# A change to a kernel

A Trainium2 kernel in raw Bass. Each change is traced through the code before it is run; then its result is given, and at the end why.

## The inputs

The reference program's inputs, by name, type and shape:

~~~text
x: float32 [32, 128, 32, 32]
L0_conv_gamma: float32 [128]
L0_conv_beta: float32 [128]
L0_conv_w_in: float32 [256, 128]
L0_conv_b_in: float32 [256]
L0_conv_w_ih: float32 [512, 256]
L0_conv_b_ih: float32 [512]
L0_conv_w_hh: float32 [512, 512]
L0_conv_b_hh: float32 [512]
L0_conv_w_out: float32 [128, 512]
L0_conv_b_out: float32 [128]
L0_ffn_router_w: float32 [128, 8]
L0_ffn_router_b: float32 [8]
L0_ffn_expert_w: float32 [8, 128, 128]
L0_ffn_expert_b: float32 [8, 128]
L1_conv_kernel: float32 [128, 9, 1, 128]
L1_conv_bias: float32 [128]
L1_ffn_W: float32 [128, 128]
L1_ffn_V: float32 [128, 128]
L1_ffn_gamma: float32 [128]
L1_ffn_beta: float32 [128]
~~~

## The kernel

This version passes the check below. Parts that the changes do not touch are left out, as marked.

~~~python
import concourse.bass as bass
from concourse import mybir
from contextlib import ExitStack
F32R = mybir.dt.float32r
F32 = mybir.dt.float32
BF16 = mybir.dt.bfloat16
U32 = mybir.dt.uint32
ALU = mybir.AluOpType
ACT = mybir.ActivationFunctionType
B, C, HH, WW = 32, 128, 32, 32
L = HH * WW
STEPS = 4
TOK = STEPS * B
GROUPS = L // STEPS
PER_ROW = WW // STEPS
IMGS = B // PER_ROW
RIN, RH = 256, 512
KI, KH = RIN // 128, RH // 128
# ... lines 19 to 25 stand in the diff
    pairs = (GROUPS + max(LAG.values()) + 1) // 2
    kind = [(stages_in(2 * p), stages_in(2 * p + 1), stages_in(2 * p + 2)) for p in range(pairs)]
    out = []
    for p in range(pairs):
        if out and kind[p] == kind[out[-1][0]]:
# ... lines 31 to 34 left out
def metaformer(nc, x, w_inT, b_in, w_ihT, b_ih, w_hhT, b_hh, w_outT, b_out, gamma0, beta0,
               router_w, router_b, expert_w, expert_b, conv_w, conv_b, ffn_w, ffn_vT, gamma1, beta1,
               lt_rows, out):
    ctx = ExitStack()
    with ctx:
        def sb(name, shape, dt=F32):
            return ctx.enter_context(nc.sbuf_tensor(name, shape, dt))
        def sem(name):
            return ctx.enter_context(nc.semaphore(name))
        X = sb("X", [128, B, L])
        XR = sb("XR", [128, 2, L])
        CI = sb("CI", [128, 2, B, WW])
        Y = sb("Y", [128, B, WW])
        WHH = sb("WHH", [128, KH, RH])
        WIH = sb("WIH", [128, KI, RH])
        WIN = sb("WIN", [128, RIN])
        WINS = sb("WINS", [128, RIN])
# ... lines 52 to 58 stand in the diff
        EB = sb("EB", [NE, C])
        RB = sb("RB", [128, NE])
        BIN = sb("BIN", [128, KI])
        ZB = sb("ZB", [128, KI])
        BOUT = sb("BOUT", [128, 1])
        CB = sb("CB", [128, 1])
        G0, B0, G1, B1 = (sb(n, [128, 1]) for n in ("G0", "B0", "G1", "B1"))
        BX = sb("BX", [3 * KH, 128], BF16)
        SEL = sb("SEL", [3 * KH, KH * B], BF16)
        IDRW = sb("IDRW", [128, 128 + NE])
        IDN, RWC = IDRW[:, 0:128], IDRW[:, 128:128 + NE]
        STX = sb("STX", [128, 2, 4, 6])
        MVX = sb("MVX", [128, 4, 4, 2])
        VX, MX0, RX, NX = (sb(n, [128, 4, 4]) for n in ("VX", "MX0", "RX", "NX"))
        IOTA = sb("IOTA", [128, NE])
        NHALF = sb("NHALF", [128, 4])
        WXS = sb("WXS", [128, GROUPS // 2, 6])
# ... lines 76 to 79 left out
        SC0, SH0, SC1, SH1, TMP0, TMP1 = (sb(n, [128, 1]) for n in ("SC0", "SH0", "SC1", "SH1", "TMP0", "TMP1"))
        XIN = sb("XIN", [128, 2, TOK])
        TH = sb("TH", [128, KI, TOK])
        INP = sb("INP", [128, 2, KI, TOK])
        HTOK = sb("HTOK", [128, 128])
        H = sb("H", [128, 2, KH, STEPS, B])
        TC = sb("TC", [128, TOK])
        TCH, TCL = (sb(n, [128, TOK], F32R) for n in ("TCH", "TCL"))
        ACC = sb("ACC", [128, C])
# ... lines 89 to 97 stand in the diff
        GB = sb("GB", [128, NE])
        GT = sb("GT", [NE, TOK])
        LG = sb("LG", [128, NE])
        MX = sb("MX", [128, 8])
        IX = sb("IX", [128, 8], U32)
# ... lines 103 to 108 left out
        bank = [ctx.enter_context(nc.psum_tensor(f"bank{i}", [128, 512], F32)) for i in range(8)]
        bPRE = bank[0:2]
        EPS_BANKS = [bank[2], bank[3]]
        bZ, bC, bT, bM = bank[4], bank[5], bank[6], bank[7]
        WXSF = WXS[:, :, :].rearrange("p t s -> p (t s)")
        BRA = WXSF[0:1, 0:RH]
        BRB = INP[0:1, :, :, :].rearrange("p a k n -> p (a k n)")
        BHI = WXSF[0:1, 512:768].bitcast(BF16)
        BMID = XIN[0:1, :, :].rearrange("p a n -> p (a n)").bitcast(BF16)
# ... lines 118 to 128 stand in the diff
        b3_ld = sem("b3_ld")
        consts = sem("consts")
        pool_own, dve_own = sem("pool_own"), sem("dve_own")
        (tin_ps, mvx_ready, rx_ready, xt_ready, tout_ps, x_ready, norm_done, ewc_ps, ewc_sb, mv0_ready, r0_ready, zb_ps, sh0_ready,
         zb_ready, ys_zero, fwt_ps, fwt_sb) = (sem(n) for n in (
             "tin_ps", "mvx_ready", "rx_ready", "xt_ready", "tout_ps", "x_ready", "norm_done", "ewc_ps", "ewc_sb", "mv0_ready", "r0_ready",
             "zb_ps", "sh0_ready", "zb_ready", "ys_zero", "fwt_ps", "fwt_sb"))
        b_split, b_rows = sem("b_split"), sem("b_rows")
        (xin_ready, z_ps, th_ready, inp_ready, pre_ready, tanh_done, ht_ps, h_sb, o_ps, tc_ready, t1_ps, moe_ps,
         mv1_ready, r1_ready, mx_ready, e_ready, g_ready, gt_ps, gt_sb, acc_ps, acc_sb, comb_done, mv2_ready,
         r2_ready, xlt_ready, t23_ps, xl_sb, cc_ready, conv_ps, y_ready, t3c_ready, t4_ps, mv3_ready, r3_ready,
         l_tok, t5_ps, lc_sb, wx_ps, wxs, spilled, xr_ld) = (sem(n) for n in (
             "xin_ready", "z_ps", "th_ready", "inp_ready", "pre_ready", "tanh_done", "ht_ps", "h_sb", "o_ps", "tc_ready", "t1_ps",
             "moe_ps", "mv1_ready", "r1_ready", "mx_ready", "e_ready", "g_ready", "gt_ps", "gt_sb",
             "acc_ps", "acc_sb", "comb_done", "mv2_ready", "r2_ready", "xlt_ready", "t23_ps", "xl_sb", "cc_ready",
             "conv_ps", "y_ready", "t3c_ready", "t4_ps", "mv3_ready", "r3_ready", "l_tok", "t5_ps", "lc_sb",
             "wx_ps", "wxs", "spilled", "xr_ld"))
        (mv4_ready, r4_ready, fws_ready, fwst_ps, fwst_sb, lr_ld, wx2_ps, pre2, y2, added, stored) = (
# ... lines 147 to 152 stand in the diff
        SEGS = segments()
# ... lines 154 to 160 stand in the diff
        W_LD = 16 * len(weights)
        sp_waits, pool_waits, dve_waits = sem("sp_waits"), sem("pool_waits"), sem("dve_waits")
        def wait_first(eng, s, value, count):
            eng.wait_ge(s, value)
            eng.sem_inc(count, 1)
        block = ctx.enter_context(nc.Block())
        def run(body):
            def over(eng):
                for p0, n in SEGS:
# ... lines 170 to 174 left out
                    else:
                        with eng.Fori(p0, p0 + n) as p:
                            pair(p, 2 * p0)
            return over
        CHUNKS = B * L // 512
        def skewed(eng, first, second, lag):
            for t in range(8):
                first(t, t % 4)
                if t >= lag:
                    second(t - lag, (t - lag) % 4)
            with eng.Fori(2, CHUNKS // 4) as k:
                for u in range(4):
                    first(k * 4 + u, u)
                    second(k * 4 + (u - lag), (u - lag) % 4)
            for t in range(CHUNKS - lag, CHUNKS):
                second(t, t % 4)
        @block.sync
        def _(sp):
            def x_chunk(k, u, first=False):
                if not first:
                    wait_first(sp, tin_ps, (k - 1) * 4 + u + 1, sp_waits)
                sp.dma_start(XS[:, u, :], x[bass.ds((k & 15) * 2 + u // 2, 1), :, 512 * (u % 2):512 * (u % 2) + 512
                                            ].rearrange("b c l -> (b c) l")).then_inc(x_ld[u], 16)
            for u in range(4):
                x_chunk(0, u, first=True)
# ... lines 200 to 205 stand in the diff
                wait_first(sp, xr_ld, 16 * r, sp_waits)
                sp.dma_start(xr_row(r), x_row(r)).then_inc(xr_ld, 16)
            def xr_row(r):
                return XR[:, bass.ds(r & 1, 1), :].rearrange("p a (b w) -> p (a b) w", b=B)
            def x_row(r):
                return x[:, :, bass.ds(some_row(r) * WW, WW)].rearrange("b c w -> c b w")
            def row(r, between=None):
                for u in range(PER_ROW):
                    wait_first(sp, lc_sb, PER_ROW * r + u + 1, sp_waits)
                    sp.dma_start(lt_rows[bass.ds(some_row(r), 1), :, u * TOK:(u + 1) * TOK].rearrange("r c n -> (r c) n"),
                                 LC[:, :]).then_inc(spilled, 16)
                    if u == 6 and between:
                        between()
            def lr_load(r):
                wait_first(sp, lr_ld, 16 * r, sp_waits)
                sp.dma_start(XR[:, bass.ds(r & 1, 1), :].rearrange("p a n -> p (a n)"),
                             lt_rows[bass.ds(some_row(r), 1), :, :].rearrange("r c n -> (r c) n")).then_inc(lr_ld, 16)
            def next_x(r):
                wait_first(sp, tc_ready, PER_ROW * (r + 2), sp_waits)
                xr_load(r + 3)
            def first_lt():
                wait_first(sp, tc_ready, GROUPS, sp_waits)
                lr_load(0)
                lr_load(1)
            wait_first(sp, tout_ps, CHUNKS, sp_waits)
            for r in range(3):
                if r == 2:
                    wait_first(sp, tc_ready, PER_ROW, sp_waits)
# ... lines 234 to 239 left out
            wait_first(sp, spilled, 16 * GROUPS, sp_waits)
            def four_rows(q, loads):
                for u in range(loads):
                    wait_first(sp, wx2_ps, 16 * q + 4 * u + 4, sp_waits)
                    lr_load(q * 4 + u + 2)
                wait_first(sp, added, 8 * q + 8, sp_waits)
                sp.dma_start(out[:, :, bass.ds((q & 7) * 4 * WW, 4 * WW)].rearrange("b c l -> c b l"),
                             X[:, :, bass.ds((q & 7) * 4 * WW, 4 * WW)]).then_inc(stored, 16)
            with sp.Fori(0, HH // 4 - 1) as q:
                four_rows(q, 4)
            four_rows(HH // 4 - 1, 2)
            wait_first(sp, stored, 16 * (HH // 4), sp_waits)
        @block.gpsimd
        def _(pool):
            own = [0]
            def link(ins):
                own[0] += 1
                ins.then_inc(pool_own, 1)
                pool.wait_ge(pool_own, own[0])
            link(nc.gpsimd.memset(IDN, 0.0))
            nc.gpsimd.affine_select(out=IDN, in_=IDN, compare_op=ALU.not_equal, fill=1.0, base=0,
                                    pattern=[[-1, 128]], channel_multiplier=1).then_inc(consts, 1)
            pool.wait_ge(consts, 1)
            nc.gpsimd.tensor_scalar(CEN[:, :], IDN, -1.0 / C, None, ALU.add).then_inc(consts, 1)
            for e in range(NE):
                nc.gpsimd.memset(IOTA[:, e:e + 1], float(e)).then_inc(consts, 1)
            link(nc.gpsimd.memset(SEL[:, :], 1.0))
            link(nc.gpsimd.affine_select(out=SEL[:, :], in_=SEL[:, :], compare_op=ALU.is_ge, fill=0.0, base=0,
# ... lines 268 to 287 stand in the diff
            rstd(R0, V0, MV0, EPS_BN, r0_ready)
            def gather(i, s):
                nc.gpsimd.tensor_copy(XIN[:, s, :].rearrange("p (s b) -> p s b", s=STEPS),
                                      X[:, :, bass.ds((i & (GROUPS - 1)) * STEPS, STEPS)].rearrange("p b s -> p s b")
                                      ).then_inc(xin_ready, 1)
            pool.wait_ge(norm_done, 64)
            pool.wait_ge(b_rows, 16 * 3 * KH)
            gather(0, 0)
# ... lines 296 to 314 stand in the diff
                if "moe" in on:
                    wait_first(pool, tc_ready, o + 1, pool_waits)
                    nc.gpsimd.tensor_copy(TCH[:, :], TC[:, :]).then_inc(tch_ready, 1)
                    pool.wait_ge(tch_ready, o + 1)
                    nc.gpsimd.tensor_tensor(TCL[:, :], TC[:, :], TCH[:, :], ALU.subtract).then_inc(tcl_ready, 1)
                if "ln" in on:
                    wait_first(pool, mv3_ready, l + 1, pool_waits)
                    nc.gpsimd.tensor_scalar(V3[:, :], MV3[:, 1:2], EPS_T, None, ALU.add).then_inc(pv3, 1)
                    pool.wait_ge(pv3, l + 1)
                    nc.gpsimd.tensor_tensor(R3[:, :], V3[:, :], NHALF[:, 0:1], ALU.pow).then_inc(r3_ready, 1)
                if "put" in on:
                    wait_first(pool, mv2_ready, n + 1, pool_waits)
                    nc.gpsimd.tensor_scalar(V2[:, :], MV2[:, 1:2], EPS_C, None, ALU.add).then_inc(pv2, 1)
                    pool.wait_ge(pv2, n + 1)
                    nc.gpsimd.tensor_tensor(R2[:, :], V2[:, :], NHALF[:, 0:1], ALU.pow).then_inc(r2_ready, 1)
                if "moe" in on:
                    wait_first(pool, mv1_ready, o + 1, pool_waits)
# ... lines 332 to 349 stand in the diff
            rstd(R4, V4, MV4, EPS_BN, r4_ready)
        @block.scalar
        def _(act):
            for dst, src in weights:
                act.dma_start(dst, src).then_inc(w_ld, 16)
            def normed(t, u):
                act.wait_ge(rx_ready, t + 1)
                for j in range(4):
                    last = nc.scalar.activation(XT[:, u, j * 128:(j + 1) * 128], bank[u][:, j * 128:(j + 1) * 128],
                                                ACT.Identity, scale=RX[:, u, j:j + 1], bias=NX[:, u, j:j + 1])
                last.then_inc(xt_ready, 1)
            def evict(t, u):
# ... lines 362 to 371 stand in the diff
                    if "rnn" in on:
                        act.wait_ge(pre_ready, STEPS * g + t + 1)
# ... lines 374 to 380 stand in the diff
                                       ).then_inc(h_sb, 1)
                step(0)
                if "put" in on:
                    act.wait_ge(acc_ps, n + 1)
                    act.wait_ge(t23_ps, n)
                    nc.scalar.copy(ACC[:, :], bT[:, 0:C]).then_inc(acc_sb, 1)
                if "z" in on:
                    act.wait_ge(z_ps, i + 1)
                    act.wait_ge(inp_ready, i)
                    for k in range(KI):
                        last = nc.scalar.activation(TH[:, k, :], bZ[:, k * TOK:(k + 1) * TOK], ACT.Tanh,
                                                    bias=ZB[:, k:k + 1])
# ... lines 393 to 402 stand in the diff
                    nc.scalar.activation(EX[:, :], MX[:, 0:1], ACT.Exp, scale=-1.0, bias=MX[:, 1:2]).then_inc(e_ready, 1)
                step(3)
# ... lines 405 to 422 stand in the diff
                for w in range(WW):
                    if w % 16 == 15 and not (first and w == 15):
                        act.wait_ge(added, 2 * r + w // 16)
                    act.wait_ge(pre2, WW * r + w + 1)
                    nc.scalar.activation(YS[:, w, :], bank[w // 16][:, (w % 16) * B:(w % 16 + 1) * B], ACT.Sigmoid,
                                         bias=SH1[:, 0:1]).then_inc(y2, 1)
            row(0, first=True)
            with act.Fori(1, HH) as r:
                row(r)
        @block.vector
        def _(dve):
            own = [0]
            def link(ins):
# ... lines 436 to 448 stand in the diff
                    last = nc.vector.bn_stats(STX[:, u % 2, j, :], bank[u][:, j * 128:(j + 1) * 128])
                last.then_inc(stx, 1)
                if not isinstance(t, int) or t >= 4:
                    over_tokens(t - 4, u)
                wait_first(dve, stx, t + 1, dve_waits)
                for j in range(4):
                    last = nc.vector.bn_aggr(MVX[:, u, j, :], STX[:, u % 2, j, :])
                last.then_inc(mv_own, 1)
                dve.wait_ge(mv_own, t + 1)
                nc.vector.tensor_scalar(MX0[:, u, :], MVX[:, u, :, 0], -1.0, None, ALU.mult)
                nc.vector.tensor_scalar(VX[:, u, :], MVX[:, u, :, 1], EPS_C, None, ALU.add).then_inc(mvx_ready, 1)
            def over_tokens(t, u):
                at = t & (CHUNKS - 1)
                dve.wait_ge(x_ready, t + 1)
                nc.vector.bn_stats(STAT0[:, bass.ds(at, 1), :].rearrange("p t s -> p (t s)"),
# ... lines 464 to 470 stand in the diff
                over_tokens(t, t % 4)
            dve.wait_ge(ewc_ps, 1)
            link(nc.vector.tensor_copy(EWH[:, 0:512], bank[0][:, :]))
            nc.vector.tensor_tensor(EWL[:, 0:512], bank[0][:, :], EWH[:, 0:512], ALU.subtract).then_inc(ewc_sb, 1)
            dve.wait_ge(ewc_ps, 2)
            link(nc.vector.tensor_copy(EWH[:, 512:1024], bank[1][:, :]))
            nc.vector.tensor_tensor(EWL[:, 512:1024], bank[1][:, :], EWH[:, 512:1024], ALU.subtract).then_inc(ewc_sb, 1)
            dve.wait_ge(ewc_ps, 3)
            nc.vector.tensor_copy(RWC, bank[2][:, 0:NE]).then_inc(ewc_sb, 1)
            dve.wait_ge(ewc_ps, 4)
            nc.vector.tensor_copy(FWT[:, :], bank[3][:, 0:C]).then_inc(ewc_sb, 1)
# ... lines 482 to 484 left out
            link(nc.vector.tensor_tensor(SC0[:, :], G0[:, :], R0[:, :], ALU.mult))
            nc.vector.tensor_scalar(WINS[:, :], WIN[:, :], SC0[:, 0:1], None, ALU.mult)
            link(nc.vector.tensor_tensor(TMP0[:, :], MV0[:, 0:1], SC0[:, :], ALU.mult))
            nc.vector.tensor_tensor(SH0[:, :], B0[:, :], TMP0[:, :], ALU.subtract).then_inc(sh0_ready, 1)
            dve.wait_ge(zb_ps, 1)
            nc.vector.tensor_tensor(ZB[:, :], bank[7][:, 0:KI], BIN[:, :], ALU.add).then_inc(zb_ready, 1)
            dve.wait_ge(consts, 14)
            def slot(i, s, on, nxt):
                o, n, l, w = i - LAG["moe"], i - LAG["put"], i - LAG["ln"], i - LAG["wx"]
                if "moe" in on:
# ... lines 495 to 497 left out
                    src = XR[:, :, :].rearrange("p a (b w) -> p (a b) w", b=B)[
                        :, bass.ds(((o >> 3) & 1) * B, B), bass.ds((o & (PER_ROW - 1)) * STEPS, STEPS)]
                    nc.vector.scalar_tensor_tensor(
                        TC[:, :].rearrange("p (s b) -> p s b", s=STEPS), bM[:, 0:TOK].rearrange("p (s b) -> p s b", s=STEPS),
                        BOUT[:, 0:1], src.rearrange("p b s -> p s b"), ALU.add, ALU.add).then_inc(tc_ready, 1)
                if "z" in on:
                    dve.wait_ge(th_ready, i + 1)
                    for k in range(KI):
                        last = nc.vector.scalar_tensor_tensor(
                            INP[:, s, k, :], bZ[:, k * TOK:(k + 1) * TOK], ZB[:, k:k + 1], TH[:, k, :],
                            ALU.add, ALU.subtract)
                    last.then_inc(inp_ready, 1)
                def experts(es):
                    for e in es:
                        src = EPS_BANKS[e // 4][:, (e % 4) * C:(e % 4 + 1) * C]
                        acc = (ACC, ACC2)[e % 2]
                        if e >= 2:
                            dve.wait_ge(comb, NE * n + e - 1)
                        if e == 1:
                            ins = nc.vector.tensor_scalar(ACC2[:, :], src, GR[:, 1:2], None, ALU.mult)
                        else:
                            ins = nc.vector.scalar_tensor_tensor(acc[:, :], src, GR[:, e:e + 1], acc[:, :], ALU.mult, ALU.add)
# ... lines 520 to 524 left out
                if "ln" in on:
                    dve.wait_ge(t4_ps, l + 1)
                    nc.vector.bn_stats(ST3[:, :], bT[:, 256:256 + C]).then_inc(st3, 1)
# ... lines 528 to 532 left out
                if "put" in on:
                    experts(range(4, NE))
                    dve.wait_ge(comb, NE * n + NE)
                    nc.vector.tensor_tensor(ACC[:, :], ACC[:, :], ACC2[:, :], ALU.add).then_inc(comb_done, 1)
                if "ln" in on:
                    dve.wait_ge(r3_ready, l + 1)
                    nc.vector.tensor_scalar(LTOK[:, :], bT[:, 256:256 + C], MV3[:, 0:1], R3[:, 0:1],
                                            ALU.subtract, ALU.mult).then_inc(l_tok, 1)
                if "put" in on:
                    dve.wait_ge(comb_done, n + 1)
                    nc.vector.bn_stats(ST2[:, :], ACC[:, :]).then_inc(st2, 1)
                    wait_first(dve, st2, n + 1, dve_waits)
                    nc.vector.bn_aggr(MV2[:, :], ST2[:, :]).then_inc(mv2_ready, 1)
                if "moe" in on:
                    dve.wait_ge(t1_ps, o + 1)
                    nc.vector.bn_stats(ST1[:, :], bT[:, 0:C]).then_inc(st1, 1)
# ... lines 549 to 554 left out
                if "moe" in on:
                    dve.wait_ge(r1_ready, o + 1)
                    nc.vector.scalar_tensor_tensor(LG[:, :], bT[:, C:C + NE], R1[:, 0:1], RB[:, :],
                                                   ALU.mult, ALU.add).then_inc(lg, 1)
# ... lines 559 to 565 left out
                    nc.vector.tensor_scalar(DN[:, :], EX[:, :], 1.0, None, ALU.add).then_inc(gate, 1)
# ... lines 567 to 569 left out
                    nc.vector.tensor_tensor(G_2[:, :], EX[:, :], G_1[:, :], ALU.mult)
                    nc.vector.tensor_scalar(GA[:, :], IOTA[:, :], IXF[:, 0:1], G_1[:, 0:1], ALU.is_equal, ALU.mult
                                            ).then_inc(gate, 1)
                    dve.wait_ge(gate, 5 * o + 4)
                    nc.vector.tensor_scalar(GB[:, :], IOTA[:, :], IXF[:, 1:2], G_2[:, 0:1], ALU.is_equal, ALU.mult
                                            ).then_inc(gate, 1)
                    dve.wait_ge(gate, 5 * o + 5)
                    nc.vector.tensor_tensor(GP[:, 0:NE], GA[:, :], GB[:, :], ALU.add).then_inc(g_ready, 1)
                    dve.wait_ge(g_ready, o + 1)
                    nc.vector.tensor_scalar(GR[:, :], GP[:, 0:NE], R1[:, 0:1], None, ALU.mult).then_inc(gr_ready, 1)
                    dve.wait_ge(gr_ready, o + 1)
                if "wx" in on and s != LAG["wx"] % 2:
                    dve.wait_ge(wx_ps, w + 1)
                    nc.vector.bn_stats(WXS[:, bass.ds((w >> 1) & (GROUPS // 2 - 1), 1), :].rearrange("p t s -> p (t s)"),
                                       bZ[:, 256:256 + 2 * TOK]).then_inc(wxs, 1)
            run(slot)(dve)
            dve.wait_ge(wxs, GROUPS // 2)
# ... lines 587 to 593 stand in the diff
            nc.vector.tensor_copy(FWST[:, :], bank[7][:, 0:C]).then_inc(fwst_sb, 1)
            with dve.Fori(0, HH) as r:
                for h in range(2):
                    dve.wait_ge(y2, WW * r + 16 * (h + 1) + 1)
                    here = X[:, :, bass.ds((r & (HH - 1)) * WW + 16 * h, 16)]
                    nc.vector.tensor_tensor(here, here, YS[:, 16 * h:16 * h + 16, :].rearrange("p w b -> p b w"),
                                            ALU.add).then_inc(added, 1)
        @block.tensor
        def _(pe):
            mm = nc.tensor.matmul
            pe.wait_ge(consts, 1)
            def tokens(t, u):
                pe.wait_ge(x_ld[u], 16 * (t // 4 + 1) if isinstance(t, int) else 4 * (t - u) + 16)
                if not isinstance(t, int) or t >= 4:
                    pe.wait_ge(xt_ready, t - 3)
                for j in range(4):
                    last = nc.tensor.transpose(bank[u][:, j * 128:(j + 1) * 128], XS[:, u, j * 128:(j + 1) * 128],
                                               IDN)
                last.then_inc(tin_ps, 1)
            def channels(t, u):
                pe.wait_ge(xt_ready, t + 1)
                if not isinstance(t, int) or t >= 4:
                    pe.wait_ge(x_ready, t - 3)
                for j in range(4):
                    last = nc.tensor.transpose(bank[4 + u][:, j * 128:(j + 1) * 128], XT[:, u, j * 128:(j + 1) * 128],
                                               IDN)
                last.then_inc(tout_ps, 1)
            skewed(pe, tokens, channels, 3)
            pe.wait_ge(norm_done, 64)
            pe.wait_ge(w_ld, W_LD)
            pe.wait_ge(consts, 2)
            for h in range(2):
                mm(bank[h][:, :], CEN[:, :], EWRAW[:, 512 * h:512 * h + 512], start=True, stop=True).then_inc(ewc_ps, 1)
            mm(bank[2][:, 0:NE], CEN[:, :], RW[:, :], start=True, stop=True).then_inc(ewc_ps, 1)
            nc.tensor.transpose(bank[3][:, 0:C], FW[:, :], IDN).then_inc(ewc_ps, 1)
            pe.wait_ge(ewc_sb, 4)
            pe.wait_ge(sh0_ready, 1)
            for k in range(KI):
                last = mm(bank[7][:, k:k + 1], WIN[:, k * 128:(k + 1) * 128], SH0[:, 0:1], start=True, stop=True)
            last.then_inc(zb_ps, 1)
            pe.wait_ge(zb_ready, 1)
            pe.wait_ge(b_rows, 16 * 3 * KH)
            pe.wait_ge(consts, 14)
            def slot(i, s, on, nxt):
                g, o, n = i - 1, i - LAG["moe"], i - LAG["put"]
                q, l, w = i - LAG["conv"], i - LAG["ln"], i - LAG["wx"]
                def inputs(t, par):
                    pre = bPRE[t % 2]
                    mm(pre[:, 0:128], SEL[:, :], BX[:, :], start=True, stop=False, skip_group_check=True)
                    for k in range(KI):
                        for j in range(KH):
                            mm(pre[B * j:B * j + B, 0:128], INP[:, par, k, t * B:(t + 1) * B],
                               WIH[:, k, j * 128:(j + 1) * 128], start=False, stop=False, skip_group_check=True)
                def step(t):
                    if "rnn" in on:
                        if not (isinstance(i, int) and i == 1 and t == 0):
                            pe.wait_ge(h_sb, STEPS * g + t)
                        ph, pt = (s, STEPS - 1) if t == 0 else (1 - s, t - 1)
                        for k in range(KH):
                            for j in range(KH):
                                last = mm(bPRE[t % 2][B * j:B * j + B, 0:128], H[:, ph, k, pt, :],
                                          WHH[:, k, j * 128:(j + 1) * 128], start=False, stop=(k == KH - 1),
                                          skip_group_check=True)
                        last.then_inc(pre_ready, 1)
                    if t < STEPS - 1 and "rnn" in on:
                        inputs(t + 1, 1 - s)
                    if t == STEPS - 1 and "z" in on:
                        pe.wait_ge(inp_ready, i + 1)
# ... lines 662 to 668 stand in the diff
                step(0)
                if "z" in on:
                    pe.wait_ge(xin_ready, i + 1)
                    if "wx" in on:
                        pe.wait_ge(wxs, w >> 1)
                    for k in range(KI):
                        last = mm(bZ[:, k * TOK:(k + 1) * TOK], WINS[:, k * 128:(k + 1) * 128], XIN[:, s, :],
                                  start=True, stop=True)
                    last.then_inc(z_ps, 1)
                if "put" in on:
                    pe.wait_ge(gt_sb, n + 1)
                    mm(bT[:, 0:C], GT[:, :], EB[:, :], start=False, stop=True, skip_group_check=True).then_inc(acc_ps, 1)
                if "moe" in on:
                    pe.wait_ge(h_sb, STEPS * (o + 1))
                    for k in range(KH):
                        last = mm(bM[:, 0:TOK], WOUT[:, k, :], H[:, s, k, :, :].rearrange("p s b -> p (s b)"),
                                  start=(k == 0), stop=(k == KH - 1))
                    last.then_inc(o_ps, 1)
                step(1)
# ... lines 688 to 713 stand in the diff
                        pe.wait_ge(l_tok, l + 1)
                    mm(bT[:, 0:C + NE], TC[:, :], IDRW[:, :], start=True, stop=True, skip_group_check=True
                       ).then_inc(t1_ps, 1)
                    if "put" in on:
                        pe.wait_ge(comb_done, n + 1)
# ... lines 719 to 722 left out
                if "moe" in on:
                    expert_part(5).then_inc(moe_ps, 1)
                if "wx" in on:
                    if "z" in on:
                        pe.wait_ge(inp_ready, i + 1)
                    else:
                        pe.wait_ge(wxs, w >> 1)
                    pe.wait_ge(lc_sb, w + 1)
# ... lines 731 to 749 stand in the diff
                at = 8 * B * (quarter % 2)
                src = XR[:, bass.ds(r & 1, 1), :].rearrange("p a (b w) -> p (a b) w", b=B)[
                    :, :, 8 * quarter:8 * quarter + 8].rearrange("p b w -> p w b")
                mm(bank[quarter // 2][:, at:at + 8 * B].rearrange("p (w b) -> p w b", b=B), FWST[:, :],
                   src, start=(quarter % 2 == 0), stop=True, skip_group_check=True).then_inc(wx2_ps, 1)
            inputs(0, 0)
            inputs(0, 1)
            def zeros(cols):
                mm(bank[6][:, 0:cols], ZERO[:, 0:128], ZERO[:, 0:cols], start=True, stop=True)
            def row(r, last_row):
                for w in range(WW):
                    pe.wait_ge(y2, WW * r + w + 1)
                    mm(bank[w // 16][:, (w % 16) * B:(w % 16 + 1) * B], VT[:, :], YS[:, (w - 1) % WW, :],
# ... lines 763 to 770 left out
            with pe.Fori(0, HH - 1) as r:
                row(r, False)
            row(HH - 1, True)
def kernel(x, L0_conv_gamma, L0_conv_beta, L0_conv_w_in, L0_conv_b_in, L0_conv_w_ih, L0_conv_b_ih, L0_conv_w_hh,
# ... lines 775 to 784 left out
    def row(v):
        return np.asarray(v).reshape(1, -1)
    ins = dict(
# ... lines 788 to 793 left out
        router_w=np.asarray(L0_ffn_router_w), router_b=np.asarray(L0_ffn_router_b),
        expert_w=np.asarray(L0_ffn_expert_w).transpose(1, 0, 2).reshape(C, NE * C), expert_b=np.asarray(L0_ffn_expert_b),
        conv_w=np.asarray(L1_conv_kernel).reshape(C, TAPS * C), conv_b=col(L1_conv_bias),
        ffn_w=np.asarray(L1_ffn_W), ffn_vT=np.asarray(L1_ffn_V).T,
# ... lines 798 to 809 left out
~~~

## The check

Each version is built for the chip and then run in the instruction-level simulator with its race detector on. The run must end, and the outputs must be finite and agree with the reference within bounds. A version can fail by a data race, a semaphore race, a deadlock, NaN or inf, wrong values, a read of memory that it has not written, or a refusal by the build. The simulator fills memory that was never written with NaN and refuses most reads of bytes that still belong to an earlier tile.

## Change 1, to the kernel above

~~~diff
--- before.py
+++ after.py
@@ -19,7 +19,7 @@
 NE = 8
 TAPS, PAD = 9, 4
 EPS_C, EPS_T, EPS_BN = 1e-6, 1e-5, 1e-5
-LAG = dict(z=0, rnn=1, moe=2, put=3, conv=PER_ROW + 3, ln=PER_ROW + 4, wx=PER_ROW + 5)
+LAG = dict(z=0, rnn=1, moe=2, put=3, conv=PER_ROW + 3, ln=PER_ROW + 5, wx=PER_ROW + 6)
 def stages_in(slot):
     return frozenset(s for s, lag in LAG.items() if 0 <= slot - lag < GROUPS)
 def segments():
@@ -52,7 +52,7 @@
         WOUT = sb("WOUT", [128, KH, C])
         EWH, EWL = (sb(n, [128, NE * C], F32R) for n in ("EWH", "EWL"))
         RW = sb("RW", [128, NE])
-        CW = sb("CW", [128, TAPS * C])
+        CWH, CWL = (sb(n, [128, TAPS * C], F32R) for n in ("CWH", "CWL"))
         FW = sb("FW", [128, C])
         FWT = sb("FWT", [128, C])
         VT = sb("VT", [128, C])
@@ -89,9 +89,9 @@
         ACC2 = sb("ACC2", [128, C])
         XLT = sb("XLT", [128, C])
         LTOK = sb("LTOK", [128, C])
-        T3C = sb("T3C", [128, TOK])
+        T3C = sb("T3C", [128, 2 * TOK])
         LC = sb("LC", [128, TOK])
-        CC = sb("CC", [128, IMGS, WW + 2 * PAD])
+        CCH, CCL = (sb(n, [128, 2 * IMGS, WW + 2 * PAD], F32R) for n in ("CCH", "CCL"))
         GP = sb("GP", [128, 128])
         GR = sb("GR", [128, NE])
         GA = sb("GA", [128, NE])
@@ -118,11 +118,12 @@
         CEN = HTOK
         BLO = TH[0:1, :, :].rearrange("p k n -> p (k n)").bitcast(BF16)
         STAT0 = H[:, 0, :, :, :].rearrange("p k s b -> p (k s b)")[:, 0:64 * 6].rearrange("p (t s) -> p t s", s=6)
-        FWS, FWST = T3C, ACC
+        FWS, FWST = T3C[:, 0:C], ACC
         XS = CI[:, :, :, :].rearrange("p a b w -> p (a b w)").rearrange("p (u n) -> p u n", u=4)
         XT = XR[:, :, :].rearrange("p a n -> p (a n)").rearrange("p (u n) -> p u n", u=4)
         EWRAW = Y[:, :, :].rearrange("p b w -> p (b w)")
         XF = X[:, :, :].rearrange("p b l -> p (b l)")
+        CWRAW = XF[:, B * L - TAPS * C:B * L]
         YS = Y[:, :, :].rearrange("p b w -> p (b w)").rearrange("p (w b) -> p w b", w=WW)
         x_ld = [sem(f"x_ld{i}") for i in range(4)]
         w_ld = sem("w_ld")
@@ -147,6 +148,7 @@
             sem(n) for n in ("mv4_ready", "r4_ready", "fws_ready", "fwst_ps", "fwst_sb", "lr_ld", "wx2_ps", "pre2",
                              "y2", "added", "stored"))
         stx, mv_own = sem("stx"), sem("mv_own")
+        ci_sum, cch_ready = sem("ci_sum"), sem("cch_ready")
         tch_ready, tcl_ready = sem("tch_ready"), sem("tcl_ready")
         (pv1, pv2, pv3, x3_ready, comb, st1, st2, st3, lg, gate, gr_ready, px1, px2) = (sem(n) for n in (
             "pv1", "pv2", "pv3", "x3_ready", "comb", "st1", "st2", "st3", "lg", "gate", "gr_ready", "px1", "px2"))
@@ -154,7 +156,7 @@
         WARM = (512, 512, 384)
         ZERO = INP[:, 0, :, :].rearrange("p k n -> p (k n)").bitcast(BF16)
         weights = [(WHH[:, :, :], w_hhT), (WIH[:, :, :], w_ihT), (WIN[:, :], w_inT), (WOUT[:, :, :], w_outT),
-                   (EWRAW, expert_w), (RW[:, :], router_w), (CW[:, :], conv_w), (FW[:, :], ffn_w), (VT[:, :], ffn_vT),
+                   (EWRAW, expert_w), (RW[:, :], router_w), (CWRAW, conv_w), (FW[:, :], ffn_w), (VT[:, :], ffn_vT),
                    (EB[:, :], expert_b), (BIN[:, :], b_in), (BOUT[:, :], b_out), (CB[:, :], conv_b),
                    (G0[:, :], gamma0), (B0[:, :], beta0), (G1[:, :], gamma1), (B1[:, :], beta1),
                    (BRA, b_ih), (BRB, b_hh), (RB[:, :], router_b.partition_broadcast(128))]
@@ -200,6 +202,10 @@
             with sp.Fori(1, 16) as k:
                 for u in range(4):
                     x_chunk(k, u)
+            sp.wait_ge(b_split, 1)
+            for j in range(KH):
+                for part, src in enumerate((BHI, BMID, BLO)):
+                    sp.dma_start(BX[3 * j + part:3 * j + part + 1, :], src[:, j * 128:(j + 1) * 128]).then_inc(b_rows, 16)
             def some_row(r):
                 return r & (HH - 1)
             def xr_load(r):
@@ -268,20 +274,28 @@
                                          pattern=[[-3, KH], [0, B]], channel_multiplier=1))
             nc.gpsimd.affine_select(out=SEL[:, :], in_=SEL[:, :], compare_op=ALU.is_ge, fill=0.0, base=2,
                                     pattern=[[3, KH], [0, B]], channel_multiplier=-1).then_inc(consts, 1)
-            nc.gpsimd.memset(CC[:, :, :], 0.0).then_inc(consts, 1)
+            nc.gpsimd.memset(CCH[:, :, :], 0.0)
+            nc.gpsimd.memset(CCL[:, :, :], 0.0).then_inc(consts, 1)
             nc.gpsimd.memset(GP[:, :], 0.0).then_inc(consts, 1)
             nc.gpsimd.memset(H[:, 1, :, :, :], 0.0).then_inc(consts, 1)
             link(nc.gpsimd.memset(NHALF[:, :], -0.5))
             def rstd(r, v, mv, eps, ready):
                 link(nc.gpsimd.tensor_scalar(v[:, :], mv[:, 1:2], eps, None, ALU.add))
                 nc.gpsimd.tensor_tensor(r[:, :], v[:, :], NHALF[:, 0:1], ALU.pow).then_inc(ready, 1)
-            with pool.Fori(0, CHUNKS // 4) as k:
+            def deviations(k):
                 for u in range(4):
                     t = k * 4 + u
                     pool.wait_ge(mvx_ready, t + 1)
                     nc.gpsimd.tensor_tensor(RX[:, u, :], VX[:, u, :], NHALF[:, :], ALU.pow).then_inc(px1, 1)
                     pool.wait_ge(px1, t + 1)
                     nc.gpsimd.tensor_tensor(NX[:, u, :], MX0[:, u, :], RX[:, u, :], ALU.mult).then_inc(rx_ready, 1)
+            with pool.Fori(0, CHUNKS // 8) as k:
+                deviations(k)
+            pool.wait_ge(w_ld, W_LD)
+            link(nc.gpsimd.tensor_copy(CWH[:, :], CWRAW))
+            link(nc.gpsimd.tensor_tensor(CWL[:, :], CWRAW, CWH[:, :], ALU.subtract))
+            with pool.Fori(CHUNKS // 8, CHUNKS // 4) as k:
+                deviations(k)
             pool.wait_ge(ewc_sb, 3)
             nc.gpsimd.memset(Y[:, :, :], 0.0).then_inc(ys_zero, 1)
             pool.wait_ge(mv0_ready, 1)
@@ -296,19 +310,23 @@
             pool.wait_ge(ys_zero, 1)
             def slot(i, s, on, nxt):
                 q, l, n, o = i - LAG["conv"], i - LAG["ln"], i - LAG["put"], i - LAG["moe"]
+                first = (s + LAG["conv"]) % 2 == 0
                 if "conv" in on:
+                    b0, row = ((q >> 1) & (PER_ROW // 2 - 1)) * 2 * IMGS, (q >> 3) & (HH - 1)
+                if "conv" in on and first:
                     if "put" in on:
                         pool.wait_ge(xl_sb, n)
                     else:
                         pool.wait_ge(xl_sb, GROUPS)
-                    pool.wait_ge(conv_ps, q)
-                    pool.wait_ge(y_ready, q)
-                    b0 = (q & (PER_ROW - 1)) * IMGS
-                    row = (q >> 3) & (HH - 1)
-                    nc.gpsimd.tensor_tensor(
-                        CC[:, :, PAD:PAD + WW],
-                        CI[:, :, :, :].rearrange("p a b w -> p (a b) w")[:, bass.ds((row & 1) * B + b0, IMGS), :],
-                        Y[:, bass.ds(b0, IMGS), :], ALU.add).then_inc(cc_ready, 1)
+                    pool.wait_ge(conv_ps, q >> 1)
+                    pool.wait_ge(y_ready, q >> 1)
+                    ci = CI[:, :, :, :].rearrange("p a b w -> p (a b) w")[:, bass.ds((row & 1) * B + b0, 2 * IMGS), :]
+                    nc.gpsimd.tensor_tensor(ci, ci, Y[:, bass.ds(b0, 2 * IMGS), :], ALU.add).then_inc(ci_sum, 1)
+                    wait_first(pool, ci_sum, (q >> 1) + 1, pool_waits)
+                    nc.gpsimd.tensor_copy(CCH[:, :, PAD:PAD + WW], ci).then_inc(cch_ready, 1)
+                    pool.wait_ge(cch_ready, (q >> 1) + 1)
+                    nc.gpsimd.tensor_tensor(CCL[:, :, PAD:PAD + WW], ci, CCH[:, :, PAD:PAD + WW], ALU.subtract
+                                            ).then_inc(cc_ready, 1)
                 if "z" in nxt:
                     wait_first(pool, z_ps, i, pool_waits)
                     gather(i + 1, 1 - s)
@@ -332,18 +350,16 @@
                     nc.gpsimd.tensor_scalar(V1[:, :], MV1[:, 1:2], EPS_T, None, ALU.add).then_inc(pv1, 1)
                     pool.wait_ge(pv1, o + 1)
                     nc.gpsimd.tensor_tensor(R1[:, :], V1[:, :], NHALF[:, 0:1], ALU.pow).then_inc(r1_ready, 1)
-                if "conv" in on:
-                    pool.wait_ge(y_ready, q + 1)
-                    pool.wait_ge(t4_ps, q)
-                    b0 = (q & (PER_ROW - 1)) * IMGS
-                    row = (q >> 3) & (HH - 1)
-                    here = X[:, bass.ds(b0, IMGS), bass.ds(row * WW, WW)]
-                    t3 = T3C[:, :].rearrange("p (b w) -> p b w", b=IMGS)
-                    nc.gpsimd.tensor_tensor(t3, here, Y[:, bass.ds(b0, IMGS), :], ALU.add).then_inc(t3c_ready, 1)
-                    wait_first(pool, t3c_ready, q + 1, pool_waits)
+                if "conv" in on and not first:
+                    pool.wait_ge(y_ready, (q >> 1) + 1)
+                    pool.wait_ge(t4_ps, q - 1)
+                    here = X[:, bass.ds(b0, 2 * IMGS), bass.ds(row * WW, WW)]
+                    t3 = T3C[:, :].rearrange("p (b w) -> p b w", w=WW)
+                    nc.gpsimd.tensor_tensor(t3, here, Y[:, bass.ds(b0, 2 * IMGS), :], ALU.add).then_inc(t3c_ready, 1)
+                    wait_first(pool, t3c_ready, (q >> 1) + 1, pool_waits)
                     nc.gpsimd.tensor_copy(here, t3).then_inc(x3_ready, 1)
             run(slot)(pool)
-            pool.wait_ge(x3_ready, GROUPS)
+            pool.wait_ge(x3_ready, GROUPS // 2)
             nc.gpsimd.memset(INP[:, 0, :, :], 0.0)
             nc.gpsimd.memset(YS[:, WW - 1, :], 0.0).then_inc(y2, 1)
             pool.wait_ge(mv4_ready, 1)
@@ -362,10 +378,6 @@
                 act.wait_ge(tout_ps, t + 1)
                 nc.scalar.copy(XF[:, bass.ds((t & (CHUNKS - 1)) * 512, 512)], bank[4 + u][:, :]).then_inc(x_ready, 1)
             skewed(act, normed, evict, 2)
-            act.wait_ge(b_split, 1)
-            for j in range(KH):
-                for part, src in enumerate((BHI, BMID, BLO)):
-                    act.dma_start(BX[3 * j + part:3 * j + part + 1, :], src[:, j * 128:(j + 1) * 128]).then_inc(b_rows, 16)
             def slot(i, s, on, nxt):
                 g, o, n, q, l = i - 1, i - LAG["moe"], i - LAG["put"], i - LAG["conv"], i - LAG["ln"]
                 def step(t):
@@ -374,7 +386,7 @@
                         nc.scalar.activation(HTOK[:, :], bPRE[t % 2][:, 0:128], ACT.Tanh).then_inc(tanh_done, 1)
                     if t == 0 and "put" in on:
                         act.wait_ge(gt_ps, n + 1)
-                        nc.scalar.copy(GT[:, :], bM[0:NE, 256:256 + TOK]).then_inc(gt_sb, 1)
+                        nc.scalar.copy(GT[:, :], bM[0:NE, 128:128 + TOK]).then_inc(gt_sb, 1)
                     if "rnn" in on:
                         act.wait_ge(ht_ps, STEPS * g + t + 1)
                         nc.scalar.copy(H[:, 1 - s, :, t, :], bPRE[t % 2][:, 128:256].rearrange("p (k b) -> p k b", k=KH)
@@ -393,10 +405,10 @@
                     last.then_inc(th_ready, 1)
                 step(1)
                 step(2)
-                if "conv" in on:
-                    act.wait_ge(conv_ps, q + 1)
-                    nc.scalar.activation(Y[:, bass.ds((q & (PER_ROW - 1)) * IMGS, IMGS), :],
-                                         bC[:, 0:TOK].rearrange("p (b w) -> p b w", b=IMGS), ACT.Relu,
+                if "conv" in on and (s + LAG["conv"]) % 2 == 1:
+                    act.wait_ge(conv_ps, (q >> 1) + 1)
+                    nc.scalar.activation(Y[:, bass.ds(((q >> 1) & (PER_ROW // 2 - 1)) * 2 * IMGS, 2 * IMGS), :],
+                                         bC[:, 0:2 * TOK].rearrange("p (b w) -> p b w", w=WW), ACT.Relu,
                                          bias=CB[:, 0:1]).then_inc(y_ready, 1)
                 if "moe" in on:
                     act.wait_ge(mx_ready, o + 1)
@@ -405,18 +417,18 @@
                 if "put" in on:
                     act.wait_ge(t23_ps, n + 1)
                     nc.scalar.copy(X[:, :, bass.ds((n & (GROUPS - 1)) * STEPS, STEPS)].rearrange("p b s -> p s b"),
-                                   bC[:, 0:TOK].rearrange("p (s b) -> p s b", s=STEPS))
+                                   bM[:, 256:256 + TOK].rearrange("p (s b) -> p s b", s=STEPS))
                     nc.scalar.copy(
                         CI[:, :, :, :].rearrange("p a b w -> p (a b) w")[
                             :, bass.ds(((n >> 3) & 1) * B, B), bass.ds((n & (PER_ROW - 1)) * STEPS, STEPS)
                         ].rearrange("p b s -> p s b"),
-                        bC[:, TOK:2 * TOK].rearrange("p (s b) -> p s b", s=STEPS)).then_inc(xl_sb, 1)
+                        bM[:, 384:384 + TOK].rearrange("p (s b) -> p s b", s=STEPS)).then_inc(xl_sb, 1)
                 if "ln" in on:
                     act.wait_ge(t5_ps, l + 1)
                     if "wx" in on:
                         act.wait_ge(wx_ps, l)
                         act.wait_ge(spilled, 16 * l)
-                    nc.scalar.copy(LC[:, :], bC[:, 2 * C:3 * C]).then_inc(lc_sb, 1)
+                    nc.scalar.copy(LC[:, :], bM[:, 0:TOK]).then_inc(lc_sb, 1)
             run(slot)(act)
             act.wait_ge(fwst_sb, 1)
             def row(r, first=False):
@@ -436,13 +448,6 @@
                 own[0] += 1
                 ins.then_inc(dve_own, 1)
                 dve.wait_ge(dve_own, own[0])
-            dve.wait_ge(w_ld, W_LD)
-            link(nc.vector.tensor_tensor(BRA, BRA, BRB, ALU.add))
-            link(nc.vector.tensor_copy(BHI[:, :], BRA))
-            link(nc.vector.tensor_tensor(BRB, BRA, BHI[:, :], ALU.subtract))
-            link(nc.vector.tensor_copy(BMID[:, :], BRB))
-            link(nc.vector.tensor_tensor(BRA, BRB, BMID[:, :], ALU.subtract))
-            nc.vector.tensor_copy(BLO[:, :], BRA).then_inc(b_split, 1)
             def over_channels(t, u):
                 dve.wait_ge(tin_ps, t + 1)
                 for j in range(4):
@@ -464,7 +469,17 @@
                                    XF[:, bass.ds(at * 512, 512)]).then_inc(norm_done, 1)
             for t in range(4):
                 over_channels(t, t)
-            with dve.Fori(1, CHUNKS // 4) as k:
+            with dve.Fori(1, CHUNKS // 8) as k:
+                for u in range(4):
+                    over_channels(k * 4 + u, u)
+            dve.wait_ge(w_ld, W_LD)
+            link(nc.vector.tensor_tensor(BRA, BRA, BRB, ALU.add))
+            link(nc.vector.tensor_copy(BHI[:, :], BRA))
+            link(nc.vector.tensor_tensor(BRB, BRA, BHI[:, :], ALU.subtract))
+            link(nc.vector.tensor_copy(BMID[:, :], BRB))
+            link(nc.vector.tensor_tensor(BRA, BRB, BMID[:, :], ALU.subtract))
+            nc.vector.tensor_copy(BLO[:, :], BRA).then_inc(b_split, 1)
+            with dve.Fori(CHUNKS // 8, CHUNKS // 4) as k:
                 for u in range(4):
                     over_channels(k * 4 + u, u)
             for t in range(CHUNKS - 4, CHUNKS):
@@ -587,7 +602,7 @@
             nc.vector.bn_aggr(MV4[:, :], WXS[:, :, :].rearrange("p t s -> p (t s)")).then_inc(mv4_ready, 1)
             dve.wait_ge(r4_ready, 1)
             link(nc.vector.tensor_tensor(SC1[:, :], G1[:, :], R4[:, :], ALU.mult))
-            nc.vector.tensor_scalar(FWS[:, :], FW[:, :], SC1[:, 0:1], None, ALU.mult).then_inc(fws_ready, 1)
+            nc.vector.tensor_scalar(FWS, FW[:, :], SC1[:, 0:1], None, ALU.mult).then_inc(fws_ready, 1)
             link(nc.vector.tensor_tensor(TMP1[:, :], MV4[:, 0:1], SC1[:, :], ALU.mult))
             link(nc.vector.tensor_tensor(SH1[:, :], B1[:, :], TMP1[:, :], ALU.subtract))
             dve.wait_ge(fwst_ps, 1)
@@ -662,7 +677,11 @@
                         inputs(0, s)
                     if t == 0 and "put" in on:
                         pe.wait_ge(g_ready, n + 1)
-                        nc.tensor.transpose(bM[:, 256:256 + TOK], GP[:, :], IDN).then_inc(gt_ps, 1)
+                        if not (isinstance(n, int) and n == 0):
+                            pe.wait_ge(xl_sb, n)
+                        if "ln" in on:
+                            pe.wait_ge(lc_sb, l)
+                        nc.tensor.transpose(bM[:, 128:128 + TOK], GP[:, :], IDN).then_inc(gt_ps, 1)
                     if "rnn" in on:
                         pe.wait_ge(tanh_done, STEPS * g + t + 1)
                         nc.tensor.transpose(bPRE[t % 2][:, 128:256], HTOK[:, :], IDN).then_inc(ht_ps, 1)
@@ -688,26 +707,32 @@
                 if "ln" in on:
                     if "put" in on:
                         pe.wait_ge(acc_sb, n + 1)
-                    pe.wait_ge(t3c_ready, l + 1)
-                    nc.tensor.transpose(bT[:, 256:256 + C], T3C[:, :], IDN).then_inc(t4_ps, 1)
-                if "conv" in on:
-                    pe.wait_ge(cc_ready, q + 1)
-                    if "ln" in on:
-                        pe.wait_ge(lc_sb, l)
+                    pe.wait_ge(t3c_ready, (l >> 1) + 1)
+                    half = TOK * ((s + LAG["ln"]) % 2)
+                    nc.tensor.transpose(bT[:, 256:256 + C], T3C[:, half:half + TOK], IDN).then_inc(t4_ps, 1)
+                second, split = (s + LAG["conv"]) % 2, 3 * 5
+                if "conv" in on and not second:
+                    pe.wait_ge(cc_ready, (q >> 1) + 1)
+                    pe.wait_ge(y_ready, q >> 1)
                 def expert_part(p):
                     h, k = p // 3, p % 3
                     tok, w4 = ((TCH, EWH), (TCH, EWL), (TCL, EWH))[k]
                     return mm(EPS_BANKS[h][:, :], tok[:, :], w4[:, 512 * h:512 * h + 512], start=(k == 0), stop=(k == 2))
                 def taps(a, b):
                     for k in range(a, b):
-                        last = mm(bC[:, 0:TOK].rearrange("p (b w) -> p b w", b=IMGS), CW[:, k * C:(k + 1) * C],
-                                  CC[:, :, k:k + WW], start=(k == 0), stop=(k == TAPS - 1))
+                        w4, tok = ((CWH, CCH), (CWH, CCL), (CWL, CCH))[k % 3]
+                        at = k // 3
+                        last = mm(bC[:, 0:2 * TOK].rearrange("p (b w) -> p b w", w=WW), w4[:, at * C:(at + 1) * C],
+                                  tok[:, :, at:at + WW], start=(k == 0), stop=(k == 3 * TAPS - 1))
                     return last
                 if "conv" in on:
-                    taps(0, TAPS - 1)
+                    taps(*((split, 3 * TAPS - 2) if second else (0, split - 2)))
                 step(2)
                 if "conv" in on:
-                    taps(TAPS - 1, TAPS).then_inc(conv_ps, 1)
+                    if second:
+                        taps(3 * TAPS - 2, 3 * TAPS).then_inc(conv_ps, 1)
+                    else:
+                        taps(split - 2, split)
                 if "moe" in on:
                     pe.wait_ge(tc_ready, o + 1)
                     if "ln" in on:
@@ -731,19 +756,17 @@
                     half = TOK * ((s + LAG["wx"]) % 2)
                     mm(bZ[:, 256 + half:256 + half + TOK], FWT[:, :], LC[:, :], start=True, stop=True).then_inc(wx_ps, 1)
                 if "ln" in on:
-                    if "conv" in on:
-                        pe.wait_ge(y_ready, q + 1)
+                    if "put" not in on:
+                        pe.wait_ge(lc_sb, l)
                     pe.wait_ge(l_tok, l + 1)
-                    nc.tensor.transpose(bC[:, 2 * C:3 * C], LTOK[:, :], IDN).then_inc(t5_ps, 1)
+                    nc.tensor.transpose(bM[:, 0:TOK], LTOK[:, :], IDN).then_inc(t5_ps, 1)
                 if "put" in on:
                     pe.wait_ge(xlt_ready, n + 1)
-                    if "conv" in on:
-                        pe.wait_ge(y_ready, q + 1)
-                    nc.tensor.transpose(bC[:, 0:C], ACC[:, :], IDN)
-                    nc.tensor.transpose(bC[:, C:2 * C], XLT[:, :], IDN).then_inc(t23_ps, 1)
+                    nc.tensor.transpose(bM[:, 256:256 + TOK], ACC[:, :], IDN)
+                    nc.tensor.transpose(bM[:, 384:384 + TOK], XLT[:, :], IDN).then_inc(t23_ps, 1)
             run(slot)(pe)
             pe.wait_ge(fws_ready, 1)
-            nc.tensor.transpose(bank[7][:, 0:C], FWS[:, :], IDN).then_inc(fwst_ps, 1)
+            nc.tensor.transpose(bank[7][:, 0:C], FWS, IDN).then_inc(fwst_ps, 1)
             pe.wait_ge(fwst_sb, 1)
             def inputs(r, quarter):
                 pe.wait_ge(lr_ld, 16 * (r + 1))
~~~

### Trace

**Step 1. Hunks in order.**
- LAG: ln 12→13, wx 13→14.
- CW becomes CWH and CWL (F32R).
- T3C doubles. CC becomes CCH and CCL with 8 images.
- FWS is a slice of T3C. CWRAW is the last 1152 columns of XF.
- New semaphores are ci_sum and cch_ready. conv_w now loads into CWRAW.
- The BX DMAs move from act to sp.
- Pool: two memsets; deviations split with the CWH/CWL build in between; conv and t3 work once per pair.
- Act: GT, t23 and t5 are read from bM; Relu covers 256 columns every second slot.
- DVE: bias split moved mid-loop; FWS operand.
- PE: GT, t5 and t23 go to bM columns 128, 0, 256 and 384, with new waits; 27 taps run over two slots in bC.

**Step 2. Space.** Growth is 4608 (CW) + 512 (T3C) + 1920 (CC) = 7040 bytes. The printed tensors add up as follows:
- X, XR, CI, Y: 151552.
- WHH, WIH, WIN, WINS, WOUT: 16384, giving 167936.
- EWH/EWL, RW, CWH/CWL, FW/FWT/VT: 18976, giving 186912.
- EB through NHALF: 2264, giving 189176.
- WXS 3072 gives 192248. SC0..TMP1, 24, gives 192272.
- XIN, TH, INP, HTOK, H: 8704, giving 200976.
- TC through LTOK: 3584, giving 204560.
- T3C, LC, CCH/CCL, GP: 4608, giving 209168.
- GR through IX: 704, giving 209872.

About 208 KiB (212992 bytes) is usable, so some 3100 bytes remain for the left-out lines and padding. Names used from those lines (statistics, V, R, EX, DN) look like a few dozen bytes each. It probably fits, but the exact total cannot be formed.

**Step 3. CWRAW aliasing X.** XF has 32768 columns and CWRAW starts at 31616, inside chunk 61. Does act's evict overwrite it before pool reads it? Evict 61 needs `tout_ps` 62, hence `xt_ready` 62, hence `rx_ready` 62. Pool raises that in `deviations(15)`, after both linked CWH and CWL operations and after `pool.wait_ge(w_ld, W_LD)`. The DMA write, the reads and the overwrite are therefore ordered. The weight DMAs wait for nothing, so pool's middle wait closes no cycle.

**Step 4. Bias split.** DVE runs it between k=7 and k=8, on WXS, INP, XIN and TH, none of which the norm phase uses. sp waits `b_split` 1 after its x loads, whose last `tin_ps` wait is 60. Pool waits `b_rows` 192 before `gather(0, 0)` writes XIN. TH and INP are written only downstream of that gather, and PE waits `b_rows` as well.

**Step 5. Memsets and consts.** The count is IDN, CEN, 8 IOTA, SEL, CCL, GP, H = 14, matching `consts, 14`. The CCH memset has no increment of its own. The CCL memset follows it in pool order, each Q7 core works its own partitions in sequence, and H's later increment completes the 14. The wait on 14 covers the pads. Float32r outputs from pool already occur as TCH and TCL; the Trainium skill does not say whether a memset of that type is special.

**Step 6. Parity.** Conv lag is 11, so `first` means s=1, i odd, q even. i=11 gives q=0; i=12 gives q=1; the last second slot is i=266, q=255. Taps run 0..12 and 13..14, then 15..24 and 25..26, all 27. k%3 and k//3 name hi·hi, hi·lo and lo·hi for nine taps. bC is touched by nothing else now, so the open group survives between the slots.

**Step 7. Conv buffers.** At q=8R, n=8R+8, so `xl_sb` ≥ n covers row R. CCH is rewritten after `conv_ps, q >> 1`, so PE is done with the previous pair. CI is summed in place: could act write that slot of CI early? Act rewrites the parity from i=8R+19. The last pool use is at i=8R+17, and PE's `cc_ready` wait there precedes the t23_ps that act needs. Relu then releases bC: the next first slot waits `y_ready, q >> 1`.

**Step 8. T3C.** At q=1 pool needs `t4_ps` 0, at q=3 it needs 2, that is l=0 and l=1. l=1 is transposed at i=14, the same slot, ahead of the taps, and needs `t3c_ready` 1, raised at i=12, besides act's `acc_sb`. No cycle. With lag 13, l even has s=1 and half 0; l odd has half 128. The final count is 128, matching `GROUPS // 2`.

**Step 9. bM, the crowded bank.** PE's order within a slot is GT, moe, t5, t23.
- GT waits `xl_sb, n` and `lc_sb, l`, so act's reads from the slot before are over. `g_ready` implies that DVE's TC read of group n is over.
- moe follows PE's `gt_sb, n + 1` wait, so act's GT read has ended.
- t5 follows `tc_ready, o + 1`, so DVE's read has ended.
- t23 follows t5. Could act read LC's source while PE writes t23? Act waits `t23_ps, n + 1` first in its program, so no.

At i=2, moe has no put, and no earlier slot uses bM. At i=258, moe is off and GT still carries the waits. From i=259, put is off and `if "put" not in on: pe.wait_ge(lc_sb, l)` guards t5. At the end, FWS's transpose into bank 7 comes after wxs, hence after the last LC copy. Only the moe matmuls accumulate in bM, back to back, so a transpose clearing bits harms no open sum.

**Step 10. New waits as deadlocks.** GT in slot i waits for act's end of slot i-1. Act there needs t23_ps, t5_ps and `wx_ps, l`, all issued by PE in slot i-1, plus a spill. Does sp block a spill? `next_x(r)` runs after `lc_sb` 8r+7, at slot 8r+19, and needs `tc_ready` 8r+16, reached in slot 8r+17. The later lag widens that gap. The lines placing `first_lt` are left out.

**Step 11. wx parity.** Lag 14 makes w odd at i odd; `s != LAG["wx"] % 2` gives s=1, and half is 128 there. z at i=16 waits `wxs` 1, the stats taken at i=15. wx waits `inp_ready`, so readers of bZ are finished. i=269 gives w=255 and 128 stats, inside the 135 pairs.

**Step 12. End phase.** FWS overwrites T3C after `r4_ready`, which pool raises after `x3_ready` 128, and after PE's last t4 through wxs.

**Step 13. Forecast.** No fault follows from the printed lines. The riskiest new access is GT into bM beside act's t23 and LC reads, closed by `pe.wait_ge(xl_sb, n)` and `pe.wait_ge(lc_sb, l)`. What remains is space, with about 3 KiB left, and float32r handling in the build. A pass is expected.

Verdict before the run: it passes the check (chance of passing: 82 in 100).

### Result

The version was refused by the build.

~~~text
AssertionError: memset: ap has dtype dt.float32r, which MEMSET cannot write (the compiler back end fails NEFF generation with NCC_IXCG864, an ISA check); memset a float32 bitcast of the access pattern instead, ap.bitcast(dt.float32), which fills it with the constant's float32 bits (a float32r matmul truncates the low 12 mantissa bits of whatever the tile holds)
  line 830, in kernel: metaformer(nc, **args, lt_rows=lt_rows, out=out)
  line 258, in metaformer: @block.gpsimd
  line 277, in _: nc.gpsimd.memset(CCH[:, :, :], 0.0)
~~~

## Trying a fix

The message says that the `memset` at line 277, `nc.gpsimd.memset(CCH[:, :, :], 0.0)`, writes an operand of dtype float32r, which MEMSET cannot write. The change set this off when it replaced `CC`, which took the default F32, by `CCH, CCL` declared with `F32R`, and kept the zero fill as two direct memsets. Step 5 left float32r memsets open and settled nothing. The build stops at the first; the next line, for `CCL`, has the same slip. The other printed memsets write F32 or BF16 tiles. A repair has to zero the pads of both tensors while they stay float32r for the taps. A float32 bitcast at each memset does that: zero is 32 clear bits, so truncating the low 12 mantissa bits leaves it zero.

~~~diff
--- before.py
+++ after.py
@@ -275,6 +275,6 @@
             nc.gpsimd.affine_select(out=SEL[:, :], in_=SEL[:, :], compare_op=ALU.is_ge, fill=0.0, base=2,
                                     pattern=[[3, KH], [0, B]], channel_multiplier=-1).then_inc(consts, 1)
-            nc.gpsimd.memset(CCH[:, :, :], 0.0)
-            nc.gpsimd.memset(CCL[:, :, :], 0.0).then_inc(consts, 1)
+            nc.gpsimd.memset(CCH[:, :, :].bitcast(F32), 0.0)
+            nc.gpsimd.memset(CCL[:, :, :].bitcast(F32), 0.0).then_inc(consts, 1)
             nc.gpsimd.memset(GP[:, :], 0.0).then_inc(consts, 1)
             nc.gpsimd.memset(H[:, 1, :, :, :], 0.0).then_inc(consts, 1)
~~~

Both memsets now name float32 operands over the same bytes, so the refusal goes, and `consts` still reaches 14. No tensor grows. The remaining risk is what the refusal hid: another build check on the float32r taps, whose `CCH` and `CCL` slices have row stride 40 and odd starts, or on float32r operands filled through float32; then a race in the new `bM` sharing. The expert matmuls already use float32r, and the printed orderings hold, so a pass is likelier than not. Chance of passing: 77 in 100.

The patched version passed the check.

The run confirms that both `.bitcast(F32)` operands are accepted and that the rest of the change passes in the simulator; the patched version was not run on a chip. The patch cures the fault: the same bytes are zeroed in the same order, and nothing of the change is given up. Copying zeros from a float32 tensor with `tensor_copy`, as `TCH` is written, would be another route, not tried. "odd starts" is half true: `at = k // 3` gives even starts too.

## Why change 1 failed

The deciding rule comes from the build's own message: the type that a memset is handed must be one that the instruction can write, and the bits to be filled may be named through another type. Before the change the padded tensor took `sb`'s default, `dt=F32`, so its zero fill was legal.

On a chip. The build refuses this version, so no program exists and nothing reaches a chip.

The trace in hindsight. Step 5 went wrong. It left open whether a memset of float32r is special, after noting that pool already writes that type into `TCH` and `TCL`. Those writes are `tensor_copy` and `tensor_tensor`; that they are accepted says nothing of memset. The printed code held a hint: no memset in the printed passing kernel has a float32r output, and these are the first. Step 13 named "float32r handling in the build" as a residual risk, beside space, and still forecast a pass. The rule itself is not printed before the message; knowledge of the builder's dtype check would have settled it.

Step 2's growth of 7040 bytes and total of 209872 recount correctly, and the patched version builds, so the space sufficed. Step 5's count of 14 also holds. The refusal came before the schedule and the orderings of steps 3 to 12 could run. The patched version changes only the operands of the two memsets and passes; no run tested any one of those orderings alone.

To carry over. When a buffer's dtype changes, as here to float32r, check every instruction that writes it, memset included, against that instruction's own legal output types; a `tensor_copy` or `tensor_tensor` that writes float32r does not vouch for a memset.
